# A change to a kernel

A Trainium2 kernel in raw Bass. Each change is traced through the code before it is run; then its result is given, and at the end why.

## The inputs

The reference program's inputs, by name, type and shape:

~~~text
x: float32 [32, 96, 32, 32]
L0_conv_ln1_w: float32 [96]
L0_conv_ln1_b: float32 [96]
L0_conv_ln2_w: float32 [96]
L0_conv_ln2_b: float32 [96]
L0_conv_in_proj_w: float32 [384, 96]
L0_conv_conv_f_w: float32 [192, 1, 4]
L0_conv_conv_f_b: float32 [192]
L0_conv_xproj_f_w: float32 [38, 192]
L0_conv_dtproj_f_w: float32 [192, 6]
L0_conv_dtproj_f_b: float32 [192]
L0_conv_A_f_log: float32 [192, 16]
L0_conv_D_f: float32 [192]
L0_conv_conv_b_w: float32 [192, 1, 4]
L0_conv_conv_b_b: float32 [192]
L0_conv_xproj_b_w: float32 [38, 192]
L0_conv_dtproj_b_w: float32 [192, 6]
L0_conv_dtproj_b_b: float32 [192]
L0_conv_A_b_log: float32 [192, 16]
L0_conv_D_b: float32 [192]
L0_conv_out_proj_w: float32 [96, 192]
L0_conv_dw1_w: float32 [96, 1, 3, 3, 3]
L0_conv_dw1_b: float32 [96]
L0_conv_pw1_w: float32 [384, 96]
L0_conv_pw1_b: float32 [384]
L0_conv_dw2_w: float32 [384, 1, 3, 3, 3]
L0_conv_dw2_b: float32 [384]
L0_conv_pw2_w: float32 [96, 384]
L0_conv_pw2_b: float32 [96]
L1_conv_W_in: float32 [96, 384]
L1_conv_b_in: float32 [384]
L1_conv_w_dw: float32 [192, 1, 3, 3]
L1_conv_b_dw: float32 [192]
L1_conv_A_log: float32 [768, 16]
L1_conv_Dp: float32 [768]
L1_conv_W_x: float32 [768, 38]
L1_conv_W_delta: float32 [6, 768]
L1_conv_b_delta: float32 [768]
L1_conv_ln_g: float32 [192]
L1_conv_ln_b: float32 [192]
L1_conv_W_out: float32 [192, 96]
L2_attn_w1: float32 [192, 96]
L2_attn_bn1_gamma: float32 [192]
L2_attn_bn1_beta: float32 [192]
L2_attn_bn1_mean: float32 [192]
L2_attn_bn1_var: float32 [192]
L2_attn_r: float32 [192, 192]
L2_attn_i: float32 [192, 192]
L2_attn_rb: float32 [192]
L2_attn_ib: float32 [192]
L2_attn_w2: float32 [96, 192]
L2_attn_bn2_gamma: float32 [96]
L2_attn_bn2_beta: float32 [96]
L2_attn_bn2_mean: float32 [96]
L2_attn_bn2_var: float32 [96]
L2_ffn_W1: float32 [384, 96]
L2_ffn_b1: float32 [384]
L2_ffn_W2: float32 [96, 384]
L2_ffn_b2: float32 [96]
L3_attn_w1: float32 [192, 96]
L3_attn_bn1_gamma: float32 [192]
L3_attn_bn1_beta: float32 [192]
L3_attn_bn1_mean: float32 [192]
L3_attn_bn1_var: float32 [192]
L3_attn_r: float32 [192, 192]
L3_attn_i: float32 [192, 192]
L3_attn_rb: float32 [192]
L3_attn_ib: float32 [192]
L3_attn_w2: float32 [96, 192]
L3_attn_bn2_gamma: float32 [96]
L3_attn_bn2_beta: float32 [96]
L3_attn_bn2_mean: float32 [96]
L3_attn_bn2_var: float32 [96]
L3_ffn_W1: float32 [384, 96]
L3_ffn_b1: float32 [384]
L3_ffn_W2: float32 [96, 384]
L3_ffn_b2: float32 [96]
~~~

## The kernel

This version passes the check below. Parts that the changes do not touch are left out, as marked.

~~~python
from contextlib import ExitStack
import numpy as np
import concourse.bass as bass
from concourse import mybir
F32 = mybir.dt.float32
F16 = mybir.dt.float16
BF16 = mybir.dt.bfloat16
F8 = mybir.dt.float8e5
ALU = mybir.AluOpType
ACT = mybir.ActivationFunctionType
AX = mybir.AxisListType
IMAGES, C, HW, SIDE = 32, 96, 1024, 32
HALF = 512
FRAMES = 8
SEQS = IMAGES // FRAMES
DI = 192
DLOW, DHIGH = 128, 64
N = 16
RANK = 6
XD = 2 * N + RANK
HID = 384
PAD = 3
LEAD = 32
HALVES = (slice(0, HALF), slice(HALF, HW))
def nth(k):
    return k + 1 + LEAD
def one(ap, i):
    return ap[bass.ds(i, 1)].rearrange("a p n -> (a p) n")
# ... lines 29 to 31 left out
    def sb(self, name, shape, dt=F32):
        return self.stack.enter_context(self.nc.sbuf_tensor(f"{self.stage}_{name}", shape, dt))
    def ps(self, name, shape, dt=F32):
        return self.stack.enter_context(self.nc.psum_tensor(f"{self.stage}_{name}", shape, dt))
    def dma_sem(self, name):
        self.taken.append(self.stack.enter_context(self.nc.semaphore(f"{self.stage}_{name}")))
        return self.taken[-1]
    def step_sems(self, *names):
        dma, made = list(self.taken), [self.dma_sem(name) for name in names]
        with self.nc.Block() as block:
            @block.sync
            def _(sp):
                for s in dma + made:
                    sp.sem_clear(s)
                for s in made:
                    sp.sem_inc(s, LEAD)
        return made
def load_all(sp, sem, pairs):
    for dst, src in pairs:
        sp.dma_start(dst, src).then_inc(sem, 16)
UNROLL = 4
def turns(eng, turn, before, after):
    for k in range(-before, UNROLL):
        turn(k, k % UNROLL)
    with eng.Fori(1, IMAGES // UNROLL - 1) as i:
        for s in range(UNROLL):
            turn(i * UNROLL + s, s)
    for k in range(IMAGES - UNROLL, IMAGES + after):
        turn(k, k % UNROLL)
def there(k):
    return not isinstance(k, int) or 0 <= k < IMAGES
# ... lines 63 to 91 left out
        s_w, s_pad = r.dma_sem("w"), r.dma_sem("pad")
        s_in = [r.dma_sem(f"in{s}") for s in range(2)]
        s_out = [r.dma_sem(f"out{q}") for q in range(4)]
        mean, cent, sqr, var, lnv, rstd, scl, xnd, proj, evac, const = r.step_sems(
            "mean", "cent", "sqr", "var", "lnv", "rstd", "scl", "xnd", "proj", "evac", "const")
        consts = [(avg[:, :], w["avg"]), (lnw[:, :], w["ln1_w"]), (lnb[:, :], w["ln1_b"]), (wt[:, :], w["in_proj"])]
        ready = 16 * len(consts)
        with nc.Block() as block:
            @block.sync
            def _(sp):
                load_all(sp, s_w, consts)
                sp.wait_ge(const, nth(0))
                for q in range(SEQS):
                    for h in range(2):
                        rows = xmp[q, h * C:(h + 1) * C, :]
                        sp.dma_start(rows[:, 0:PAD], zero[:, 0:PAD]).then_inc(s_pad, 16)
                        sp.dma_start(rows[:, PAD + FRAMES * HW:], zero[:, PAD:]).then_inc(s_pad, 16)
                with sp.Fori(0, FRAMES) as c:
                    for j in range(SEQS):
                        k = c * SEQS + j
                        sp.wait_ge(cent, nth(k - 2))
                        sp.dma_start(xin[:, j % 2, :], one(x, FRAMES * j + c)).then_inc(s_in[j % 2], 16)
                sp.wait_ge(s_pad, 16 * 4 * SEQS)
# ... lines 115 to 199 left out
        dts = r.sb("dts", [XD, 2, HW])
        rest = r.sb("rest", [2 * N, 2, HW])
        parts = r.sb("parts", [2 * N, 2, 3, HW], BF16)
        xs, ab, ln, dl = (r.sb(n, [128, 2, HW]) for n in ("xs", "ab", "ln", "dl"))
        cw = r.sb("cw", [128, 3, 5]); wx = r.sb("wx", [128, 3, XD])
        wd = r.sb("wd", [XD, DI]); bd = r.sb("bd", [128, 3])
        px = r.ps("px", [XD, 2, HW]); pd = r.ps("pd", [128, 2, HW])
        s_w = r.dma_sem("w")
        s_in = [r.dma_sem(f"in{p}") for p in range(2)]
        s_u = [r.dma_sem(f"u{p}") for p in range(2)]
        s_bc = [r.dma_sem(f"bc{h}") for h in range(2)]
        s_dl = [r.dma_sem(f"dl{q}") for q in range(2)]
        taps, conv, silu, xd, hi, dtc, res, mid, lo, dtm, outd, absd, expd, lnd, sumd, passed = r.step_sems(
            "taps", "conv", "silu", "xd", "hi", "dtc", "res", "mid", "lo", "dtm", "outd", "absd", "expd", "lnd", "sumd", "passed")
        consts = [(cw[:, :, :], w["cw"]), (wx[:, :, :], w["wx"]), (wd[2 * N:XD, :], w["wd"]), (bd[:, :], w["bd"])]
        ready = 16 * len(consts)
# ... lines 216 to 220 left out
            def _(sp):
                load_all(sp, s_w, consts)
                with sp.Fori(0, FRAMES) as c:
                    at = sp.snap((7 - c) * HW + PAD if back else c * HW)
                    for p in range(2):
                        k = c * 2 + p
                        sp.wait_ge(conv, nth(k - 2))
                        sp.sem_inc(passed, 1)
                        for h in range(2):
                            sp.dma_start(xb[:, p, h, 0:HW + PAD], xmp[2 * p + h, 0:DLOW, bass.ds(at, HW + PAD)])\
                              .then_inc(s_in[p], 16)
                            sp.dma_start(xb[64 * h:64 * h + 64, p, 2, 0:HW + PAD],
                                         xmp[2 * p + h, DLOW:DI, bass.ds(at, HW + PAD)]).then_inc(s_in[p], 16)
# ... lines 234 to 353 left out
        dl, u, du = (r.sb(n, [128, 3, HW]) for n in ("dl", "u", "du"))
# ... lines 355 to 358 left out
        yo = r.sb("yo", [128, 2, HW])
        a = r.sb("a", [128, kinds, N]); dd = r.sb("dd", [128, kinds])
        st = r.sb("st", [128, 3, N])
        selt = r.sb("sel", [6 * N, N, 128], BF16); idt = r.sb("id", [128, 128])
        pb = r.ps("pb", [128, HW]); pc = r.ps("pc", [128, 2, HW]); py = r.ps("py", [128, HW])
        s_w = r.dma_sem("w")
        s_in = [r.dma_sem(f"in{s}") for s in range(3)]
        s_y = [r.dma_sem(f"y{s}") for s in range(2)]
        aexp, anegd, bmm, bcp, cmm, expd, dud, dbud, scan, kept, hcd, ymm, fin, cleared = r.step_sems(
            "aexp", "aneg", "bmm", "bcp", "cmm", "expd", "dud", "dbud", "scan", "kept", "hcd", "ymm", "fin", "cleared")
        consts = [(a[:, :, :], alog), (dd[:, :], skip), (selt[:, :, :], sel), (idt[:, :], ident)]
        ready = 16 * len(consts)
# ... lines 371 to 374 left out
            def _(sp):
                load_all(sp, s_w, consts)
                with sp.Fori(0, outer) as g, sp.Fori(0, inner) as i:
                    turn = sp.snap(g * inner + i)
                    for t in range(UN):
                        m = turn * UN + t
                        sp.wait_ge(fin, nth(m - 3))
                        srcs = loads(g, i, t)
                        sp.dma_start(dl[:, t % 3, :], srcs[0]).then_inc(s_in[t % 3], 16)
                        sp.dma_start(u[:, t % 3, :], srcs[1]).then_inc(s_in[t % 3], 16)
                        for half in range(2):
                            sp.dma_start(bc[3 * N * half:3 * N * (half + 1), t % 3, :, :], srcs[2 + half])\
                              .then_inc(s_in[t % 3], 16)
# ... lines 388 to 537 left out
        wo = r.sb("wo", [128, 2, C])
        po = r.ps("po", [C, 2, HW]); pm = r.ps("pm", [C, 2, HW])
        s_w = r.dma_sem("w")
        s_in = [r.dma_sem(f"in{s}") for s in range(2)]
        s_xm = [r.dma_sem(f"xm{s}") for s in range(2)]
        s_n = [r.dma_sem(f"n{s}") for s in range(2)]
        const, ysum, gate, proj, resid, mean, cent, sqr, var, lnv, rstd, scl, xnd, passed = r.step_sems(
            "const", "ysum", "gate", "proj", "resid", "mean", "cent", "sqr", "var", "lnv", "rstd", "scl", "xnd", "passed")
        consts = [(avg[:, :], w["avg"]), (lnw[:, :], w["ln2_w"]), (lnb[:, :], w["ln2_b"]), (wo[:, 0, :], w["wo"][0:DLOW, :]),
                  (wo[0:DHIGH, 1, :], w["wo"][DLOW:DI, :])]
        ready = 16 * len(consts)
        parts = ((0, slice(0, DLOW)), (1, slice(0, DHIGH)))
# ... lines 550 to 664 left out
def depthwise(nc, stage, rows, src, dst, taps_w, bias, ident, tiles, volumes, turns, deep, func):
    order = [(0, 0, 0)] + [(0, y, x) for y in (-1, 0, 1) for x in (-1, 0, 1) if (y, x) != (0, 0)]
# ... lines 667 to 682 left out
    for i, (f, _) in enumerate(plan):
        last[f] = i
    with ExitStack() as stack:
# ... lines 686 to 691 left out
        s_w = r.dma_sem("w")
        s_in = [r.dma_sem(f"in{v}") for v in range(volumes)]
        s_out = [r.dma_sem(f"out{f}") for f in range(4)]
        dg, pet, seeded, tapd, done, *framed = r.step_sems("dg", "pet", "seeded", "tapd", "done", "framed0", "framed1")
        consts = [(wt[:, :, :], taps_w), (bt[:, :], bias), (idt[:, :], ident)]
        ready = 16 * len(consts)
        TAPS = len(plan)
        with nc.Block() as block:
            @block.sync
            def _(sp):
                load_all(sp, s_w, consts)
                with sp.Fori(0, turns) as i:
                    for v in range(volumes):
                        for parity in range(2):
                            sp.wait_ge(framed[parity], nth(i * (volumes * FRAMES // 2) + (v - volumes) * (FRAMES // 2) + FRAMES // 2 - 1))
                        sp.dma_start(vol[:, v, :, :], src(i, v)).then_inc(s_in[v], 16)
# ... lines 708 to 754 left out
            def _(dve):
# ... lines 756 to 760 left out
                with dve.Fori(0, turns) as i:
                    for v in range(volumes):
                        dve.wait_ge(s_in[v], i * 16 + 16)
                        seen = {}
                        for n, (f, (z, y, x)) in enumerate(plan):
# ... lines 766 to 771 left out
                            ys, xs = span(y, 0, SIDE), span(x, 0, SIDE)
# ... lines 773 to 783 left out
def l0_expand(nc, g1, w, hid):
    TILES = HID // 128
    with ExitStack() as stack:
# ... lines 787 to 790 left out
        s_w = r.dma_sem("w")
        s_in = [r.dma_sem(f"in{s}") for s in range(2)]
        s_out = [r.dma_sem(f"out{t}") for t in range(TILES)]
        proj, evac = r.step_sems("proj", "evac")
        consts = [(wt[:, :], w["pw1"]), (bt[:, :], w["pw1_b"])]
        with nc.Block() as block:
            @block.sync
            def _(sp):
                load_all(sp, s_w, consts)
                with sp.Fori(0, IMAGES // 2) as i:
                    for s in range(2):
                        k = i * 2 + s
                        sp.wait_ge(proj, nth(k * TILES - 2 * TILES + TILES - 1))
                        sp.dma_start(g[:, s, :], one(g1, k)).then_inc(s_in[s], 16)
            @block.tensor
            def _(pe):
                pe.wait_ge(s_w, 16 * len(consts))
                with pe.Fori(0, IMAGES // 2) as i:
                    for s in range(2):
                        pe.wait_ge(s_in[s], i * 16 + 16)
                        for t in range(TILES):
                            q = i * 2 * TILES + s * TILES + t
                            pe.wait_ge(evac, nth(q - 2))
                            for hs in HALVES:
                                mm = pe.matmul(pp[:, (s * TILES + t) % 2, hs], wt[:, t * 128:(t + 1) * 128], g[:, s, hs],
                                               start=True, stop=True)
                            mm.then_inc(proj, 1)
            @block.scalar
            def _(act):
                act.wait_ge(s_w, 16 * len(consts))
                with act.Fori(0, IMAGES // 2) as i:
                    for s in range(2):
                        for t in range(TILES):
                            q = i * 2 * TILES + s * TILES + t
                            act.wait_ge(proj, nth(q))
                            act.wait_ge(s_out[t], i * 32 + s * 16)
                            act.activation(out[:, t, :], pp[:, (s * TILES + t) % 2, :], ACT.Identity,
                                           bias=bt[:, t:t + 1]).then_inc(evac, 1)
                            act.wait_ge(evac, nth(q))
                            act.dma_start(one(hid[:, t], i * 2 + s), out[:, t, :]).then_inc(s_out[t], 16)
                for t in range(TILES):
                    act.wait_ge(s_out[t], 16 * IMAGES)
def l1_in_proj(nc, g2, xm, w, x0, xx, zs):
    TILES = HID // 128
    OUTS = ((0, 128), (128, 128), (256, 128), (384, 64))
    with ExitStack() as stack:
# ... lines 837 to 843 left out
        s_w = r.dma_sem("w")
        s_in = [r.dma_sem(f"in{s}") for s in range(2)]
        s_x = [r.dma_sem(f"x{s}") for s in range(2)]
        s_out = [r.dma_sem(f"out{q}") for q in range(4)]
        const, back, resid, summed, mean, neg, cent, sqd, var, lnv, rstd, xnd, proj, evac = r.step_sems(
            "const", "back", "resid", "summed", "mean", "neg", "cent", "sqd", "var", "lnv", "rstd", "xnd", "proj", "evac")
        consts = [(w2[:, :, :], w["pw2"]), (b2[:, :], w["pw2_b"]), (grp[:, :], w["grp"]), (wi[:, :], w["W_in"]),
                  (bi[:, :], w["b_in"])]
        ready = 16 * len(consts)
        SUM, NEG, SS, LNV, RSTD = range(5)
        with nc.Block() as block:
            @block.sync
            def _(sp):
                load_all(sp, s_w, consts)
                with sp.Fori(0, IMAGES // 2) as i:
                    for s in range(2):
                        k = i * 2 + s
                        sp.wait_ge(resid, nth(k - 2))
                        sp.dma_start(g[:, s, :, :], g2[bass.ds(k, 1)].rearrange("a t p n -> p (a t) n")).then_inc(s_in[s], 16)
                        sp.dma_start(xin[:, s, :], one(xm, k)).then_inc(s_in[s], 16)
            @block.vector
            def _(dve):
                dve.memset(eps[:, :], 1e-5).then_inc(const, 1)
                dve.wait_ge(s_w, ready)
                with dve.Fori(0, IMAGES // 2) as i:
                    for s in range(2):
                        k = i * 2 + s
                        dve.wait_ge(back, nth(k))
                        dve.wait_ge(s_x[s], i * 16)
                        dve.wait_ge(cent, nth(k - 2))
                        dve.scalar_tensor_tensor(out=xo[:, s, :], in0=po[:, :], scalar=b2[:, 0:1], in1=xin[:, s, :],
                                                 op0=ALU.add, op1=ALU.add).then_inc(resid, 1)
                    for s in range(2):
                        k = i * 2 + s
                        dve.wait_ge(mean, nth(k))
                        dve.tensor_scalar(stats[:, s, NEG:NEG + 1], pg[:, s, 0:1], -1.0, None, ALU.mult).then_inc(neg, 1)
# ... lines 880 to 909 left out
            def _(act):
                act.wait_ge(s_w, ready)
                act.wait_ge(const, nth(0))
                with act.Fori(0, IMAGES // 2) as i:
# ... lines 914 to 919 left out
                    for s in range(2):
# ... lines 921 to 923 left out
                        act.activation(xc[:, s, :], xo[:, s, :], ACT.Identity, bias=stats[:, s, NEG:NEG + 1]).then_inc(cent, 1)
# ... lines 925 to 927 left out
                    for s in range(2):
                        k = i * 2 + s
                        act.wait_ge(var, nth(k))
                        act.activation(stats[:, s, LNV:LNV + 1], pg[:, s, 0:1], ACT.Ln, bias=eps[:, 0:1]).then_inc(lnv, 1)
                    for s in range(2):
                        k = i * 2 + s
                        act.wait_ge(lnv, nth(k))
                        act.activation(stats[:, s, RSTD:RSTD + 1], stats[:, s, LNV:LNV + 1], ACT.Exp, scale=-0.5).then_inc(rstd, 1)
                        act.wait_ge(rstd, nth(k))
                        act.activation(xc[:, s, :], xc[:, s, :], ACT.Copy, scale=stats[:, s, RSTD:RSTD + 1]).then_inc(xnd, 1)
                    for s in range(2):
                        k = i * 2 + s
                        for q, (_, m) in enumerate(OUTS):
                            act.wait_ge(proj, nth(4 * k + q))
                            act.wait_ge(s_out[q], i * 32 + s * 16)
                            act.activation(out[0:m, q, :], pp[0:m, q % 2, :], ACT.Identity if q < 2 else ACT.Silu,
                                           bias=bi[0:m, q:q + 1]).then_inc(evac, 1)
                            act.wait_ge(evac, nth(4 * k + q))
                            dst = (one(xx[:, q], k) if q < 2 else
                                   one(zs[:, 0:DLOW, :] if q == 2 else zs[:, DLOW:DI, :], k))
                            act.dma_start(dst, out[0:m, q, :]).then_inc(s_out[q], 16)
                for s in range(2):
# ... lines 950 to 1085 stand in the diff
    with ExitStack() as stack:
        r = Room(nc, "l1s", stack)
        dl, du = (r.sb(n, [128, 2, HT, HW]) for n in ("dl", "du"))
# ... lines 1089 to 1093 left out
        yo = r.sb("yo", [128, 2, HW])
        a = r.sb("a", [128, T, N]); dd = r.sb("dd", [128, T]); dsum = r.sb("dsum", [128, len(OUTS)])
        selt = r.sb("sel", [3 * N, N, 128], BF16); idt = r.sb("id", [128, 128])
        pb = r.ps("pb", [128, HW]); pc = r.ps("pc", [128, HW]); py = r.ps("py", [128, 2, HW])
        s_w = r.dma_sem("w")
        s_in = [r.dma_sem(f"in{s}") for s in range(2)]
        s_y = [r.dma_sem(f"y{s}") for s in range(2)]
        aexp, anegd, skipd, bmm, bcp, cmm, ccp, expd, dud, dbud, scan, hcd, ymm, fin = r.step_sems(
            "aexp", "aneg", "skipd", "bmm", "bcp", "cmm", "ccp", "expd", "dud", "dbud", "scan", "hcd", "ymm", "fin")
        consts = [(a[:, :, :], alog), (dd[:, :], skip), (selt[:, :, :], sel), (idt[:, :], ident)]
# ... lines 1104 to 1109 stand in the diff
                load_all(sp, s_w, consts)
                with sp.Fori(0, IMAGES) as b:
                    for half in range(2):
                        sp.wait_ge(fin, nth((b - 1) * 4 + half * 2 + 1))
                        sp.dma_start(bc[:, half, :, :], bcs[bass.ds(b, 1)].rearrange("b q p n l -> (b p n) q l"))\
# ... lines 1115 to 1122 stand in the diff
                    first = pool.snap(b * STEPS)
                    for s in range(STEPS):
                        half, n, j = s // HALF_STEPS, s % HALF_STEPS // HT, s % HT
                        rnd = s // HT
                        if n == 0:
                            pool.wait_ge(dud, nth(b * T + half * HT + j))
                        if j == 0:
                            pool.wait_ge(bcp, nth(b * ROUNDS + rnd))
                        pool.wait_ge(scan, nth(first + s - 3))
                        pool.tensor_tensor(dbu[:, s % 3, :], du[:, half, j, :], bb[:, rnd % 3, :], ALU.mult)\
                            .then_inc(dbud, 1)
            @block.tensor
            def _(pe):
                pe.wait_ge(s_w, ready)
# ... lines 1137 to 1173 left out
            def _(dve):
                dve.wait_ge(s_w, ready)
                dve.wait_ge(aexp, nth(0))
                dve.tensor_scalar(a[:, :, :], a[:, :, :], -1.0, None, ALU.mult).then_inc(anegd, 1)
                for o, tiles in enumerate(OUTS):
                    if len(tiles) == 2:
                        dve.tensor_tensor(dsum[:, o:o + 1], dd[:, tiles[0]:tiles[0] + 1], dd[:, tiles[1]:tiles[1] + 1],
                                          ALU.add).then_inc(skipd, 1)
                    else:
                        dve.tensor_copy(dsum[:, o:o + 1], dd[:, tiles[0]:tiles[0] + 1]).then_inc(skipd, 1)
                dve.wait_ge(skipd, nth(len(OUTS) - 1))
                with dve.Fori(0, IMAGES) as b:
                    first = dve.snap(b * STEPS)
# ... lines 1187 to 1193 stand in the diff
                        if s % HT == 0:
                            dve.wait_ge(ccp, nth(b * ROUNDS + rnd))
                        dve.wait_ge(scan, nth(first + s))
                        dve.wait_ge(ymm, nth(first + s - 3))
                        dve.tensor_tensor(pr[:, s % 3, :], h[:, s % 3, :], cc[:, rnd % 2, :], ALU.mult).then_inc(hcd, 1)
                    def finish(o):
# ... lines 1200 to 1206 stand in the diff
                    for s in range(STEPS):
                        dve.wait_ge(expd, nth(first + s))
                        dve.wait_ge(dbud, nth(first + s))
                        dve.wait_ge(hcd, nth(first + s - 3))
                        dve.tensor_tensor_scan(h[:, s % 3, :], da[:, s % 3, :], dbu[:, s % 3, :], 0.0,
                                               ALU.mult, ALU.add).then_inc(scan, 1)
# ... lines 1213 to 1222 left out
            def _(act):
                act.wait_ge(s_w, ready)
                act.activation(a[:, :, :], a[:, :, :], ACT.Exp).then_inc(aexp, 1)
                act.wait_ge(anegd, nth(0))
                with act.Fori(0, IMAGES) as b:
                    first = act.snap(b * STEPS)
                    def copy_b(rnd):
                        act.wait_ge(bmm, nth(b * ROUNDS + rnd))
                        act.wait_ge(dbud, nth(first + HT * (rnd - 2) - 1))
                        act.activation(bb[:, rnd % 3, :], pb[:, :], ACT.Copy).then_inc(bcp, 1)
# ... lines 1233 to 1258 left out
def l1_out_proj(nc, x0, ys, zs, w, x1):
    with ExitStack() as stack:
# ... lines 1261 to 1266 left out
        wo = r.sb("wo", [128, 2, C])
        po = r.ps("po", [C, 2, HW]); pm = r.ps("pm", [128, 2, HW])
        s_w = r.dma_sem("w")
        s_in = [r.dma_sem(f"in{s}") for s in range(2)]
        s_x = [r.dma_sem(f"x{s}") for s in range(2)]
        const, added, ysum, mean, cent, sqr, var, lnv, rstd, scl, gate, proj, resid = r.step_sems(
            "const", "added", "ysum", "mean", "cent", "sqr", "var", "lnv", "rstd", "scl", "gate", "proj", "resid")
        consts = [(avg[:, :], w["avg192"]), (lg[:, :], w["ln_g"]), (lb[:, :], w["ln_b"]), (wo[:, 0, :], w["wo"][0:DLOW, :]),
                  (wo[0:DHIGH, 1, :], w["wo"][DLOW:DI, :])]
        ready = 16 * len(consts)
        def tiles(s):
            return ((0, slice(0, DLOW), ya[:, s], za[:, s], sa[:, s]), (1, slice(0, DHIGH), yb[:, s], zb[:, s], sb_[:, s]))
# ... lines 1279 to 1381 left out
def attention(nc, stage, t_in, w, t_out):
# ... lines 1383 to 1385 left out
    with ExitStack() as stack:
# ... lines 1387 to 1394 left out
        xs, xd = (r.sb(n, [H2, 2, 2, HALF]) for n in ("xs", "xd"))
# ... lines 1396 to 1406 left out
        s_w = r.dma_sem("w")
        s_in = [r.dma_sem(f"in{s}") for s in range(UNROLL)]
# ... lines 1409 to 1413 left out
        consts = [(avg[:, :], w["avg"]), (w1[:, :], w["w1"]), (w2[:, :, :], w["w2"]), (pick[:, :, :], w["pick"]),
                  (bn1[:, :, :], w["bn1"]), (bn2[:, :], w["bn2"]), (cplx[:, :, :], w["cplx"]), (fe[:, :, :, :], w["fe"]),
                  (fo[:, :, :], w["fo"]), (ie[:, :, :, :], w["ie"]), (io[:, :, :, :], w["io"])]
        ready = 16 * len(consts)
        GAMMA, BETA, MEAN, VAR = range(4)
        FOLDS = 8
        with nc.Block() as block:
            @block.sync
            def _(sp):
                load_all(sp, s_w, consts)
                stream(sp, t_in, xin, s_in, t_out, xo, s_x, resid, passed)
# ... lines 1425 to 1551 left out
            def _(dve):
# ... lines 1553 to 1571 left out
                def turn(k, s):
# ... lines 1573 to 1634 left out
def quant_ffn(nc, stage, t_in, w, t_out):
    TILES = HID // 128
    with ExitStack() as stack:
# ... lines 1638 to 1649 left out
        s_w = r.dma_sem("w")
        s_in = [r.dma_sem(f"in{s}") for s in range(UNROLL)]
        s_x = [r.dma_sem(f"x{s}") for s in range(2)]
        (const, mean, cent, sqr, var, lnv, rstd, xnd, mm1, ev1, bias1, cast, castd, mm2, ev2, bias2, resid, passed) = r.step_sems(
            "const", "mean", "cent", "sqr", "var", "lnv", "rstd", "xnd", "mm1", "ev1", "bias1", "cast", "castd", "mm2",
            "ev2", "bias2", "resid", "passed")
        consts = [(avg[:, :], w["avg"]), (w1[:, :], w["W1"]), (w2[:, :, :], w["W2"]), (b1[:, :], w["b1"]), (b2[:, :], w["b2"])]
        ready = 16 * len(consts)
        ON_POOL = 2
        with nc.Block() as block:
            @block.sync
            def _(sp):
                load_all(sp, s_w, consts)
                stream(sp, t_in, xin, s_in, t_out, xo, s_x, resid, passed)
            @block.gpsimd
            def _(pool):
                def turn(k, s):
                    if there(k):
                        for t in range(ON_POOL):
                            pool.wait_ge(bias1, nth(TILES * k + t))
                            pool.wait_ge(mm2, nth(k - 2))
                            pool.sem_inc(passed, 1)
                            pool.tensor_copy(h8[:, s % 2, t, :], z16[:, s % 2, t, :], saturate=False).then_inc(cast, 1)
                turns(pool, turn, 2, 1)
            @block.vector
            def _(dve):
                dve.memset(eps[:, :], 1e-5).then_inc(const, 1)
                dve.wait_ge(s_w, ready)
# ... lines 1678 to 1683 left out
                def turn(k, s):
                    def add_bias(t):
                        dve.wait_ge(ev1, nth(TILES * k + t))
                        dve.wait_ge(cast, nth(ON_POOL * (k - 2) + min(t, ON_POOL - 1)))
# ... lines 1688 to 1699 stand in the diff
                        dve.wait_ge(mm1, nth(TILES * (k - 1) + TILES - 1))
                        dve.sem_inc(passed, 1)
                        dve.tensor_tensor(x8[:, p, :], xc[:, p, :], sq[:, p, :], ALU.mult, saturate=False).then_inc(xnd, 1)
                    if there(k):
                        add_bias(1)
                        add_bias(2)
                        dve.wait_ge(bias1, nth(TILES * k + 2))
                        dve.wait_ge(mm2, nth(k - 2))
                        dve.sem_inc(passed, 1)
                        dve.tensor_copy(h8[:, s % 2, 2, :], z16[:, s % 2, 2, :], saturate=False).then_inc(castd, 1)
                    if there(k - 1):
                        p = (s - 1) % 2
                        dve.wait_ge(ev2, nth(k - 1))
                        dve.tensor_scalar(p16[:, p, :], o16[:, p, :], b2[:, 0:1], None, ALU.add).then_inc(bias2, 1)
                        dve.wait_ge(bias2, nth(k - 1))
                        dve.wait_ge(s_x[p], (k - 1 - p) * 8)
                        dve.tensor_tensor(xo[:, p, :], xin[:, (s - 1) % UNROLL, :], p16[:, p, :], ALU.add).then_inc(resid, 1)
                turns(dve, turn, 2, 1)
            @block.tensor
            def _(pe):
                pe.wait_ge(s_w, ready)
                pe.wait_ge(const, nth(6))
                def turn(k, s):
                    def hidden(t):
                        pe.wait_ge(xnd, nth(k))
                        pe.wait_ge(ev1, nth(TILES * k + t - 2))
                        pe.sem_inc(passed, 1)
# ... lines 1727 to 1758 left out
            def _(act):
                act.wait_ge(const, nth(0))
                def turn(k, s):
# ... lines 1762 to 1785 left out
def build(nc, x, w, out):
    def dram(name, shape, dt=F32):
        return nc.dram_tensor(name, shape, dt).ap()
    units = (2 * FRAMES * 3, 128, HW)
    parts = (IMAGES, 2, 3, N, HW)
# ... lines 1791 to 1793 left out
    for back in (False, True):
        d = "b" if back else "f"
        us, dls, ys = (dram(f"l0{n}{d}", units) for n in ("us", "dls", "ys"))
        bcs = dram(f"l0bcs{d}", parts, BF16)
        ws = {n: w[f"{n}_{d}"] for n in ("cw", "wx", "wd", "bd", "alog", "skip")}
# ... lines 1799 to 1809 left out
    hid, g2 = (dram(n, (IMAGES, 3, 128, HW)) for n in ("hid", "g2"))
    l0_expand(nc, g1, w, hid)
    depthwise(nc, "dw2", 128, lambda i, v: hid[bass.ds(i * FRAMES, FRAMES), v].rearrange("b p n -> p b n"),
              lambda i, v, f: one(g2[:, v], i * FRAMES + f),
              w["dw2"], w["dw2_b"], w["ident"], 3, 3, 4, True, ACT.Gelu)
    x0, x1 = (dram(n, (IMAGES, C, HW)) for n in ("x0", "x1"))
    xx, u1 = (dram(n, (IMAGES, 2, 128, HW)) for n in ("xx", "u1"))
    z1 = dram("z1", (IMAGES, DI, HW))
    l1_in_proj(nc, g2, xm, w, x0, xx, z1)
# ... lines 1819 to 1829 stand in the diff
        own = {n[:-2]: ap for n, ap in w.items() if n.endswith(f"_{layer}")} | {n: w[n] for n in ("avg", "fe", "fo", "ie", "io", "pick")}
        mixed = dram(f"mixed{layer}", (IMAGES, C, HW))
        attention(nc, f"att{layer}", now, own, mixed)
        after = out if layer == 3 else dram("t2", (IMAGES, C, HW))
# ... lines 1834 to 1838 left out
    for half in range(2):
# ... lines 1840 to 1860 left out
def arranged(v):
    f = np.float32
    cat = np.concatenate
    def column(a):
        return a.reshape(-1, 1)
    def tiles(a, n):
        return a.reshape(n, 128, *a.shape[1:]).swapaxes(0, 1)
# ... lines 1868 to 1874 left out
    for d in "fb":
        taps = cat([v[f"L0_conv_conv_{d}_w"].reshape(DI, 4), column(v[f"L0_conv_conv_{d}_b"])], 1)
        wx = bc_first(v[f"L0_conv_xproj_{d}_w"].T)
# ... lines 1878 to 1890 left out
    w["pw2"] = tiles(v["L0_conv_pw2_w"].T, 3)
    w["pw2_b"] = column(v["L0_conv_pw2_b"])
    def twice(a):
        return tiles(cat([a, a[DLOW:]]), 2)
    half = cat([np.r_[0:DLOW], np.r_[DI:DI + DLOW], np.r_[DLOW:DI, DI + DLOW:2 * DI]])
    order = cat([half, half + 2 * DI])
    wi, bi = v["L1_conv_W_in"], v["L1_conv_b_in"]
    w["W_in"] = cat([wi[:, :DI], wi[:, DLOW:DI], wi[:, DI:]], 1)
    w["b_in"] = cat([bi[:DI], bi[DLOW:DI], bi[DI:], np.zeros(64, f)]).reshape(4, 128).T
# ... lines 1900 to 1907 stand in the diff
    w["wo_1"] = v["L1_conv_W_out"]
    for layer in (2, 3):
        a, b = f"L{layer}_attn_", f"L{layer}_ffn_"
        def chunks(c):
            return c.reshape(2, C).T
        def norm(p):
            return np.stack([v[a + p + q] for q in ("_gamma", "_beta", "_mean", "_var")])
        w[f"w1_{layer}"] = cat([v[a + "w1"].T, np.ones((1, DI), f)])
        w[f"w2_{layer}"] = v[a + "w2"].T.reshape(2, C, C).swapaxes(0, 1)
# ... lines 1917 to 1941 left out
~~~

## The check

Each version is built for the chip and then run in the instruction-level simulator with its race detector on. The run must end, and the outputs must be finite and agree with the reference within bounds. A version can fail by a data race, a semaphore race, a deadlock, NaN or inf, wrong values, a read of memory that it has not written, or a refusal by the build. The simulator fills memory that was never written with NaN and refuses most reads of bytes that still belong to an earlier tile.

## Change 1, to the kernel above

~~~diff
--- before.py
+++ after.py
@@ -950,136 +950,147 @@
                     act.wait_ge(s_x[s], 16 * IMAGES // 2)
                 for q in range(4):
                     act.wait_ge(s_out[q], 16 * IMAGES)
-def l1_scan_inputs(nc, u1, w, us, dls, bcs):
+def l1_scan_inputs(nc, u1, w, dls, bcs):
     U_OF = (0, 0, 1, 2, 2, 3)
-    T = 6
+    T, GT = 6, 3
+    DT = slice(2 * N, XD + 1)
     with ExitStack() as stack:
         r = Room(nc, "l1p", stack)
         u = r.sb("u", [128, 2, 4, HW])
-        dts = r.sb("dts", [XD, 2, HW]); rest = r.sb("rest", [2 * N, 2, HW]); parts = r.sb("parts", [2 * N, 2, 3, HW], BF16)
-        xs, ab, ln, dl = (r.sb(n, [128, 2, HW]) for n in ("xs", "ab", "ln", "dl"))
-        wx = r.sb("wx", [128, T, XD]); wd = r.sb("wd", [XD, T, 128]); bd = r.sb("bd", [128, T])
-        px = r.ps("px", [XD, 2, HW]); pd = r.ps("pd", [128, 2, HW])
+        dts = r.sb("dts", [XD + 1, 2, HW]); rest = r.sb("rest", [2 * N, HW]); parts = r.sb("parts", [2 * N, 2, 3, HW], BF16)
+        ab, ln = (r.sb(n, [128, GT, HW]) for n in ("ab", "ln"))
+        dl = r.sb("dl", [128, T, HW])
+        wx = r.sb("wx", [128, T, XD]); wd = r.sb("wd", [XD + 1, T, 128])
+        px = r.ps("px", [XD, HW]); pd = r.ps("pd", [128, GT, HW])
         s_w = r.dma_sem("w")
         s_in = [r.dma_sem(f"in{s}") for s in range(2)]
-        s_u = [r.dma_sem(f"u{s}") for s in range(2)]
         s_bc = [r.dma_sem(f"bc{s}") for s in range(2)]
-        s_dl = [r.dma_sem(f"dl{s}") for s in range(2)]
-        flip, xd, hi, dtc, res, mid, lo, dtm, outd, absd, expd, lnd, sumd, passed = r.step_sems(
-            "flip", "xd", "hi", "dtc", "res", "mid", "lo", "dtm", "outd", "absd", "expd", "lnd", "sumd", "passed")
-        consts = [(wx[:, :, :], w["wx"]), (wd[2 * N:XD, :, :], w["wd"]), (bd[:, :], w["bd"])]
+        s_dl = [r.dma_sem(f"dl{g}") for g in range(2)]
+        const, flip, xd, hi, dtc, res, mid, lo, dtm, plus, absd, expd, lnd, sumd, passed = r.step_sems(
+            "const", "flip", "xd", "hi", "dtc", "res", "mid", "lo", "dtm", "plus", "absd", "expd", "lnd", "sumd", "passed")
+        consts = [(wx[:, :, :], w["wx"]), (wd[DT, :, :], w["wd"])]
         ready = 16 * len(consts)
+        groups = (range(GT), range(GT, T))
         with nc.Block() as block:
             @block.sync
             def _(sp):
                 load_all(sp, s_w, consts)
-                with sp.Fori(0, IMAGES // 2) as i:
-                    stored = sp.snap(i * 16)
-                    for s in range(2):
-                        k = i * 2 + s
-                        sp.wait_ge(s_u[s], stored)
+                def turn(k, s):
+                    if there(k + 2):
+                        sp.wait_ge(xd, nth(2 * k + 1))
                         sp.sem_inc(passed, 1)
-                        sp.wait_ge(xd, nth(k - 2))
+                        sp.dma_start(u[:, s % 2, 0:2, :], u1[bass.ds(k + 2, 1)].rearrange("a t p n -> p (a t) n"))\
+                          .then_inc(s_in[s % 2], 16)
+                    if there(k):
+                        for g, tiles in enumerate(groups):
+                            sp.wait_ge(sumd, nth(T * k + tiles[-1]))
+                            sp.sem_inc(passed, 1)
+                            sp.dma_start(dls[bass.ds(k, 1), GT * g:GT * g + GT].rearrange("a t p n -> p (a t) n"),
+                                         dl[:, GT * g:GT * g + GT, :]).then_inc(s_dl[g], 16)
+                    if there(k + 1):
+                        p = (s + 1) % 2
+                        sp.wait_ge(lo, nth(k + 1))
                         sp.sem_inc(passed, 1)
-                        sp.dma_start(u[:, s, 0:2, :], u1[bass.ds(k, 1)].rearrange("a t p n -> p (a t) n")).then_inc(s_in[s], 16)
+                        for q in range(2):
+                            dst = bcs[bass.ds(k + 1, 1), q].rearrange("a p n l -> n (a p) l")
+                            sp.dma_start(dst, parts[N * q:N * q + N, p, :, :]).then_inc(s_bc[p], 16)
+                turns(sp, turn, 2, 0)
+                for s in range(2):
+                    sp.wait_ge(s_bc[s], 32 * IMAGES // 2)
+                    sp.wait_ge(s_dl[s], 16 * IMAGES)
+            @block.gpsimd
+            def _(pool):
+                def turn(k, s):
+                    if there(k):
+                        for t in range(T):
+                            pool.wait_ge(lnd, nth(T * k + t))
+                            pool.tensor_tensor(dl[:, t, :], dl[:, t, :], ln[:, t % GT, :], ALU.add).then_inc(sumd, 1)
+                turns(pool, turn, 0, 0)
             @block.vector
             def _(dve):
-                dve.wait_ge(s_w, ready)
-                with dve.Fori(0, IMAGES // 2) as i:
-                    for s in range(2):
-                        k = i * 2 + s
-                        dve.wait_ge(hi, nth(k))
-                        dve.wait_ge(lo, nth(k - 2))
-                        dve.tensor_tensor(rest[:, s, :], px[0:2 * N, s, :], parts[:, s, 0, :], ALU.subtract).then_inc(res, 1)
-                        dve.wait_ge(mid, nth(k))
-                        dve.tensor_tensor(parts[:, s, 2, :], rest[:, s, :], parts[:, s, 1, :], ALU.subtract).then_inc(lo, 1)
-                    for s in range(2):
-                        for t0 in range(0, T, 2):
-                            for t in (t0, t0 + 1):
-                                q, qs = (i * 2 + s) * T + t, t % 2
-                                dve.wait_ge(outd, nth(q))
-                                dve.wait_ge(expd, nth(q - 2))
-                                dve.scalar_tensor_tensor(out=ab[:, qs, :], in0=xs[:, qs, :], scalar=-1.0, in1=xs[:, qs, :],
-                                                         op0=ALU.mult, op1=ALU.min).then_inc(absd, 1)
-                            for t in (t0, t0 + 1):
-                                q, qs = (i * 2 + s) * T + t, t % 2
-                                dve.wait_ge(lnd, nth(q))
-                                dve.wait_ge(s_dl[qs], i * 96 + s * 48 + t // 2 * 16)
-                                dve.scalar_tensor_tensor(out=dl[:, qs, :], in0=xs[:, qs, :], scalar=0.0,
-                                                         in1=ln[:, qs, :], op0=ALU.max, op1=ALU.add).then_inc(sumd, 1)
+                dve.memset(dts[DT, :, :], 1.0).then_inc(const, 1)
+                def turn(k, s):
+                    def minus_abs(g):
+                        if there(k):
+                            dve.wait_ge(s_dl[g], k * 16)
+                            for t in groups[g]:
+                                dve.wait_ge(dtm, nth(T * k + t))
+                                dve.tensor_scalar(dl[:, t, :], pd[:, t % GT, :], 0.0, None, ALU.max).then_inc(plus, 1)
+                            for t in groups[g]:
+                                dve.wait_ge(plus, nth(T * k + t))
+                                dve.wait_ge(expd, nth(T * k + t - GT))
+                                dve.scalar_tensor_tensor(out=ab[:, t % GT, :], in0=dl[:, t, :], scalar=-2.0,
+                                                         in1=pd[:, t % GT, :], op0=ALU.mult, op1=ALU.add).then_inc(absd, 1)
+                    minus_abs(0)
+                    if there(k + 1):
+                        p = (s + 1) % 2
+                        dve.wait_ge(hi, nth(k + 1))
+                        dve.wait_ge(lo, nth(k))
+                        dve.tensor_tensor(rest[:, :], px[0:2 * N, :], parts[:, p, 0, :], ALU.subtract).then_inc(res, 1)
+                    minus_abs(1)
+                    if there(k + 1):
+                        dve.wait_ge(mid, nth(k + 1))
+                        dve.tensor_tensor(parts[:, p, 2, :], rest[:, :], parts[:, p, 1, :], ALU.subtract).then_inc(lo, 1)
+                turns(dve, turn, 1, 0)
             @block.tensor
             def _(pe):
                 pe.wait_ge(s_w, ready)
-                with pe.Fori(0, IMAGES // 2) as i:
-                    for s in range(2):
-                        k = i * 2 + s
-                        pe.wait_ge(s_in[s], i * 16 + 16)
-                        pe.wait_ge(flip, nth(k))
-                        pe.wait_ge(res, nth(k - 2))
-                        pe.wait_ge(dtc, nth(k - 2))
-                        for hs in HALVES:
+                def turn(k, s):
+                    def project(half):
+                        if there(k + 1):
+                            p, hs = (s + 1) % 2, HALVES[half]
+                            if half == 0:
+                                pe.wait_ge(flip, nth(k + 1))
+                                pe.wait_ge(res, nth(k))
+                                pe.wait_ge(dtc, nth(k))
                             for t in range(T):
-                                mm = pe.matmul(px[:, s, hs], wx[:, t, :], u[:, s, U_OF[t], hs], start=(t == 0), stop=(t == T - 1))
-                        mm.then_inc(xd, 1)
-                    for s in range(2):
-                        for t in range(T):
-                            q, qs = (i * 2 + s) * T + t, t % 2
-                            pe.wait_ge(dtc, nth(i * 2 + s))
-                            pe.wait_ge(outd, nth(q - 2))
-                            for hs in HALVES:
-                                mm = pe.matmul(pd[:, qs, hs], wd[2 * N:XD, t, :], dts[2 * N:XD, s, hs], start=True, stop=True)
-                            mm.then_inc(dtm, 1)
+                                mm = pe.matmul(px[:, hs], wx[:, t, :], u[:, p, U_OF[t], hs], start=(t == 0), stop=(t == T - 1))
+                            mm.then_inc(xd, 1)
+                    def deltas(tiles):
+                        if there(k):
+                            pe.wait_ge(dtc, nth(k))
+                            for t in tiles:
+                                pe.wait_ge(absd, nth(T * k + t - GT))
+                                for hs in HALVES:
+                                    mm = pe.matmul(pd[:, t % GT, hs], wd[DT, t, :], dts[DT, s % 2, hs], start=True, stop=True)
+                                mm.then_inc(dtm, 1)
+                    project(0)
+                    deltas(groups[0])
+                    project(1)
+                    deltas(groups[1])
+                turns(pe, turn, 1, 0)
             @block.scalar
             def _(act):
                 act.wait_ge(s_w, ready)
-                with act.Fori(0, IMAGES // 2) as i:
-                    for s in range(2):
-                        k = i * 2 + s
-                        act.wait_ge(s_in[s], i * 16 + 16)
-                        act.wait_ge(xd, nth(k - 2))
-                        act.wait_ge(s_u[s], i * 16)
-                        act.activation(u[:, s, 2:4, :], u[:, s, 0:2, ::-1], ACT.Copy).then_inc(flip, 1)
-                        act.wait_ge(flip, nth(k))
-                        act.dma_start(us[bass.ds(k, 1)].rearrange("a t p n -> p (a t) n"), u[:, s, :, :]).then_inc(s_u[s], 16)
-                        act.wait_ge(xd, nth(k))
-                        act.wait_ge(s_bc[s], i * 32)
-                        act.activation(parts[:, s, 0, :], px[0:2 * N, s, :], ACT.Copy).then_inc(hi, 1)
-                        act.wait_ge(dtm, nth(T * (k - 2) + T - 1))
-                        act.activation(dts[2 * N:XD, s, :], px[2 * N:XD, s, :], ACT.Copy).then_inc(dtc, 1)
-                    for s in range(2):
-                        k = i * 2 + s
-                        act.wait_ge(res, nth(k))
-                        act.activation(parts[:, s, 1, :], rest[:, s, :], ACT.Copy).then_inc(mid, 1)
-                        act.wait_ge(lo, nth(k))
-                        act.wait_ge(mid, nth(k))
-                        for q in range(2):
-                            dst = bcs[bass.ds(k, 1), q].rearrange("a p n l -> n (a p) l")
-                            act.dma_start(dst, parts[N * q:N * q + N, s, :, :]).then_inc(s_bc[s], 16)
-                    for s in range(2):
-                        for t0 in range(0, T, 2):
-                            for t in (t0, t0 + 1):
-                                q, qs = (i * 2 + s) * T + t, t % 2
-                                act.wait_ge(dtm, nth(q))
-                                act.wait_ge(sumd, nth(q - 2))
-                                act.activation(xs[:, qs, :], pd[:, qs, :], ACT.Identity, bias=bd[:, t:t + 1]).then_inc(outd, 1)
-                            for t in (t0, t0 + 1):
-                                q, qs = (i * 2 + s) * T + t, t % 2
-                                act.wait_ge(absd, nth(q))
-                                act.wait_ge(sumd, nth(q - 2))
-                                act.activation(ln[:, qs, :], ab[:, qs, :], ACT.Exp).then_inc(expd, 1)
-                            for t in (t0, t0 + 1):
-                                q, qs = (i * 2 + s) * T + t, t % 2
-                                act.wait_ge(expd, nth(q))
-                                act.activation(ln[:, qs, :], ln[:, qs, :], ACT.Ln, bias=1.0).then_inc(lnd, 1)
-                            for t in (t0, t0 + 1):
-                                q, qs = (i * 2 + s) * T + t, t % 2
-                                act.wait_ge(sumd, nth(q))
-                                act.dma_start(one(dls[:, t], i * 2 + s), dl[:, qs, :]).then_inc(s_dl[qs], 16)
-                for s in range(2):
-                    act.wait_ge(s_u[s], 16 * IMAGES // 2)
-                    act.wait_ge(s_bc[s], 32 * IMAGES // 2)
-                    act.wait_ge(s_dl[s], 48 * IMAGES)
-def l1_scans(nc, dls, us, bcs, ys, alog, skip, sel, ident):
+                act.wait_ge(const, nth(0))
+                def turn(k, s):
+                    def log_term(tiles):
+                        if there(k):
+                            for t in tiles:
+                                act.wait_ge(absd, nth(T * k + t))
+                                act.wait_ge(sumd, nth(T * k + t - GT))
+                                act.activation(ln[:, t % GT, :], ab[:, t % GT, :], ACT.Exp).then_inc(expd, 1)
+                            for t in tiles:
+                                act.wait_ge(expd, nth(T * k + t))
+                                act.activation(ln[:, t % GT, :], ln[:, t % GT, :], ACT.Ln, bias=1.0).then_inc(lnd, 1)
+                    p = (s + 1) % 2
+                    log_term(groups[0])
+                    if there(k + 1):
+                        act.wait_ge(xd, nth(2 * (k + 1) + 1))
+                        act.wait_ge(dtm, nth(T * (k - 1) + T - 1))
+                        act.activation(dts[2 * N:XD, p, :], px[2 * N:XD, :], ACT.Copy).then_inc(dtc, 1)
+                        act.wait_ge(s_bc[p], (k + 1 - p) * 16)
+                        act.activation(parts[:, p, 0, :], px[0:2 * N, :], ACT.Copy).then_inc(hi, 1)
+                    if there(k + 2):
+                        act.wait_ge(s_in[s % 2], (k + 2 - s % 2) * 8 + 16)
+                        act.wait_ge(xd, nth(2 * k + 1))
+                        act.activation(u[:, s % 2, 2:4, :], u[:, s % 2, 0:2, ::-1], ACT.Copy).then_inc(flip, 1)
+                    if there(k + 1):
+                        act.wait_ge(res, nth(k + 1))
+                        act.activation(parts[:, p, 1, :], rest[:, :], ACT.Copy).then_inc(mid, 1)
+                    log_term(groups[1])
+                turns(act, turn, 2, 0)
+def l1_scans(nc, dls, u1, bcs, ys, alog, skip, sel, ident):
     T, HT = 6, 3
     STEPS, HALF_STEPS, ROUNDS = T * N, HT * N, 2 * N
     OUTS = ((0, 1), (2,), (3, 4), (5,))
@@ -1104,6 +1115,8 @@
         ready = 16 * len(consts)
         def loaded(eng, b, half):
             eng.wait_ge(s_in[half], b * 48 + 48)
+        def in_order(half, tile):
+            return u[:, half, tile, ::-1] if half else u[:, half, tile, :]
         with nc.Block() as block:
             @block.sync
             def _(sp):
@@ -1115,8 +1128,8 @@
                           .then_inc(s_in[half], 16)
                         sp.dma_start(dl[:, half, :, :], dls[bass.ds(b, 1), HT * half:HT * half + HT].rearrange(
                             "a t p n -> p (a t) n")).then_inc(s_in[half], 16)
-                        sp.dma_start(u[:, half, :, :], us[bass.ds(b, 1), 2 * half:2 * half + 2].rearrange(
-                            "a t p n -> p (a t) n")).then_inc(s_in[half], 16)
+                        sp.dma_start(u[:, half, :, :], u1[bass.ds(b, 1)].rearrange("a t p n -> p (a t) n"))\
+                          .then_inc(s_in[half], 16)
             @block.gpsimd
             def _(pool):
                 with pool.Fori(0, IMAGES) as b:
@@ -1187,7 +1200,7 @@
                     def times_u(half, j):
                         if j == 0:
                             loaded(dve, b, half)
-                        dve.tensor_tensor(du[:, half, j, :], dl[:, half, j, :], u[:, half, j // 2, :], ALU.mult)\
+                        dve.tensor_tensor(du[:, half, j, :], dl[:, half, j, :], in_order(half, j // 2), ALU.mult)\
                            .then_inc(dud, 1)
                     def times_c(s):
                         rnd = s // HT
@@ -1200,7 +1213,7 @@
                         half, j = o // 2, o % 2
                         dve.wait_ge(ymm, nth(first + half * HALF_STEPS + HALF_STEPS - 2 + j))
                         dve.wait_ge(s_y[j], b * 32 + half * 16)
-                        dve.scalar_tensor_tensor(out=yo[:, j, :], in0=u[:, half, j, :], scalar=dsum[:, o:o + 1],
+                        dve.scalar_tensor_tensor(out=yo[:, j, :], in0=in_order(half, j), scalar=dsum[:, o:o + 1],
                                                  in1=py[:, j, :], op0=ALU.mult, op1=ALU.add).then_inc(fin, 1)
                     for j in range(HT):
                         times_u(0, j)
@@ -1688,12 +1701,12 @@
                         dve.wait_ge(castd, nth(k - 2))
                         dve.tensor_scalar(z16[:, s % 2, t, :], y16[:, s % 2, t, :], b1[:, t:t + 1], 0.0, ALU.add, ALU.max)\
                            .then_inc(bias1, 1)
-                    if there(k):
-                        add_bias(0)
                     if there(k + 2):
                         p = s % 2
                         dve.wait_ge(mean, nth(k + 2))
                         dve.tensor_tensor(xc[:, p, :], xin[:, (s + 2) % UNROLL, :], pm[:, :], ALU.subtract).then_inc(cent, 1)
+                    if there(k):
+                        add_bias(0)
                     if there(k + 1):
                         p = (s + 1) % 2
                         dve.wait_ge(rstd, nth(k + 1))
@@ -1819,11 +1832,11 @@
     depthwise(nc, "l1dw", 128, lambda i, v: xx[bass.ds(i * FRAMES, FRAMES), v].rearrange("b p n -> p b n"),
               lambda i, v, f: one(u1[:, v], i * FRAMES + f),
               w["l1dw"], w["l1dw_b"], w["ident"], 2, 2, 4, False, ACT.Silu)
-    us1 = dram("us1", (IMAGES, 4, 128, HW)); bcs1 = dram("bcs1", parts, BF16)
+    bcs1 = dram("bcs1", parts, BF16)
     dls1 = dram("dls1", (IMAGES, 6, 128, HW)); ys1 = dram("ys1", (IMAGES, 4, 128, HW))
-    ws = {n: w[f"{n}_1"] for n in ("wx", "wd", "bd", "alog", "skip", "ln_g", "ln_b", "wo")} | {"avg192": w["avg192"]}
-    l1_scan_inputs(nc, u1, ws, us1, dls1, bcs1)
-    l1_scans(nc, dls1, us1, bcs1, ys1, ws["alog"], ws["skip"], w["sel1"], w["ident"])
+    ws = {n: w[f"{n}_1"] for n in ("wx", "wd", "alog", "skip", "ln_g", "ln_b", "wo")} | {"avg192": w["avg192"]}
+    l1_scan_inputs(nc, u1, ws, dls1, bcs1)
+    l1_scans(nc, dls1, u1, bcs1, ys1, ws["alog"], ws["skip"], w["sel1"], w["ident"])
     l1_out_proj(nc, x0, ys1, z1, ws, x1)
     now = x1
     for layer in (2, 3):
@@ -1900,8 +1913,7 @@
     w["l1dw"] = twice(v["L1_conv_w_dw"].reshape(DI, 9))
     w["l1dw_b"] = twice(v["L1_conv_b_dw"])
     w["wx_1"] = tiles(bc_first(v["L1_conv_W_x"])[order], 6)
-    w["wd_1"] = v["L1_conv_W_delta"][:, order].reshape(RANK, 6, 128)
-    w["bd_1"] = tiles(v["L1_conv_b_delta"][order], 6)
+    w["wd_1"] = cat([v["L1_conv_W_delta"], v["L1_conv_b_delta"][None]])[:, order].reshape(RANK + 1, 6, 128)
     w["alog_1"] = tiles(v["L1_conv_A_log"][order], 6)
     w["skip_1"] = tiles(v["L1_conv_Dp"][order], 6)
     w["ln_g_1"], w["ln_b_1"] = twice(v["L1_conv_ln_g"]), twice(v["L1_conv_ln_b"])
~~~

### Trace

1. The diff, hunk by hunk.
 - `l1_scan_inputs`: drops `us`, `xs`, `bd`. `dts`/`wd` gain row 38. `px` becomes [38,1024] and `pd` [128,3,1024]. `dl` holds six tiles, `rest` one slot. New semaphores are `const` and `plus`. Stores move to SP, the final add to GpSimd, and loops to `turns`.
 - `l1_scans`: loads `u1` for both halves, with `in_order` reversing half 1 in `times_u` and `finish`.
 - `quant_ffn`: `add_bias(0)` moves behind the `cent` block.
 - `build`/`arranged`: `us1` and `bd_1` go; `wd_1` gets the bias as a seventh row.

2. Space. PSUM: `px` takes 4 KiB (2 banks) and `pd` 12 KiB (6 banks), 16 KiB exactly, eight banks as before (8+8 KiB). SBUF per partition: u 32, dts 8, rest 4, parts 12, ab+ln 24, dl 24, wx+wd about 4 KiB, near 108 KiB. Both fit.

3. Shapes of the folded bias. `DT` is 32:39, seven rows. `wd_1` is (7,768) reordered to (7,6,128), matching `wd[DT, :, :]`. Who writes `dts` row 38? `dve.memset(dts[DT, :, :], 1.0)` writes rows 32–38 of both slots, starting at partition 32. ACT copies into 32:38 only after `act.wait_ge(const, nth(0))` (33 = 32+1). PE reads after `dtc`, hence after the memset. Both matmul operands start at 32. Rows 0–31 are never read.

4. Arithmetic. `dl = max(x,0)`, then `ab = -2*dl + x`: for x=3 it gives -3, for x=-3 it gives -3, so -|x|. `ln = ln(1+exp(-|x|))`, and GpSimd adds it to `dl`. That is the same softplus. The STT takes one PSUM input and one SBUF input, within the one-PSUM-input limit that the Trainium skill states for VectorE. GpSimd touches only SBUF.

5. `u` slots. SP's load of image k+2 waits `xd` nth(2k+1), both halves of image k. At k=-2 and -1 that is nth(-3)=30 and nth(-1)=32, met by LEAD=32. At k=0 it is 34, the second half of image 0. ACT's `s_in` targets are image 0: 16, image 1: (1-1)*8+16=16, image 2: 32; image 31 in slot 1: 256 = 16 loads × 16. `flip` also waits `xd` of image k before rewriting tiles 2:4. PE waits `flip`, which carries the load.

6. Single `px`. Could PE overwrite it while ACT or DVE reads? `project(0)` for k+1 waits `res` nth(k) and `dtc` nth(k); `res` follows `hi`. ACT starts after the second half's `xd`. Do ACT and DVE collide in one bank? DVE reads quadrant 0 after `hi`; ACT's earlier `dtc` read was in quadrant 1 and precedes `hi` in a strict FIFO queue. No other ACT read of `px` comes until the next projection, which waits `res`. Each half has its own bank and closes its accumulation group.

7. `pd`. PE writes slot t%3 after `absd` nth(6k+t-3). DVE's first read, in `plus`, precedes the STT, which waits `plus`, so `absd` covers both reads. ACT never reads `pd`. Across images, t=0 of image 1 waits `absd` of index 3, the right slot.

8. `dl`, `ab`, `ln`. DVE writes `dl` group g after `s_dl[g]` reaches 16k: 0 for image 0, 16 for image 1, 496 for image 31, all earlier stores. GpSimd's in-place add waits `lnd`, which follows `expd` and so `absd`, DVE's last read of that `dl` tile. SP stores after `sumd` of the group's last tile; the count includes all three increments. `ab` reuse waits `expd` three back; `ln` reuse waits `sumd` three back.

9. `rest`, `parts`, `dts`. `res` for k+1 waits `lo` nth(k), and `lo` waited `mid`, so both readers are done. ACT's `hi` for image m waits `s_bc` (m-p)*16: image 2 needs 32, two stores in slot 0; image 31 needs 480, fifteen pairs. The `lo` write follows `mid` and thereby `hi`. `dts` slot reuse waits `dtm` nth(6(k-1)+5), all deltas of k-1; at k=-1 this is nth(-7)=26, met.

10. Is there a wait cycle? Prologue: SP loads 0 and 1; ACT flips 0; PE projects 0; ACT makes `dtc`, `hi`, `flip(1)`; DVE `res(0)`; ACT `mid(0)`; DVE `lo(0)`; SP stores image 0's B/C. Turn 0: PE projects half 0 of image 1 and makes deltas 0–2; DVE gives `absd` 0–2; ACT gives `lnd` 0–2. PE projects half 1 and makes deltas 3–5. ACT takes `dtc(1)`, `hi(1)` and flips 2, whose load SP issues first in turn 0 on `xd(0)`. DVE gives `res(1)`, ACT `mid(1)`. DVE handles tiles 3–5 with `expd` 0–2 present, then ACT finishes its second group. SP stores both groups, freeing turn 1's `s_dl`≥16. A middle turn repeats this. At k=30 and 31, `there` removes loads, then projections; every removed producer's waiter is removed alike. SP ends on 512 for each `s_bc` and `s_dl`, 32×16 each.

11. Semaphore reuse across DMAs: a new increment of `s_in`, `s_dl` or `s_bc` follows the previous wait through `flip`/`xd`, `absd`/`sumd`, and `hi`/`lo`. The two B/C stores share one semaphore but only their full 32 is awaited.

12. `l1_scans`. Both halves receive two tiles of `u1`, still three DMAs and 48 per image. Old tiles 2 and 3 were tiles 0 and 1 reversed along n; `u[:, half, tile, ::-1]` reproduces that for `U_OF` 2,2,3 through j//2 = 0,0,1. A negative step was already used by the ACT copy. Reuse of `u` still goes through `fin`. Some neighbouring lines are left out, but the waits in the hunks are unchanged.

13. `quant_ffn`. Can `mean(k+2)` need `add_bias(0)` of k? `mm2(k)` cannot be the path, since it needs `castd(k)`, which was already behind `cent(k+2)`. `hidden` waits `ev1`, not `bias1`. The full PE and ACT orders are left out.
 Does `cent(k+2)` lose cover for `xc`? Formerly `ev1` of k implied `xnd(k)`. From k=1 on, its last DVE reader, `xnd(k)`, ran in turn k-1 before `add_bias(1)` and `add_bias(2)`, and DVE then waited `bias1` nth(3(k-1)+2). The Trainium skill calls the VectorE queue strict FIFO, so that later completion covers the read. ACT's `sqr` precedes `xnd` through `rstd`.

14. Weighing. No fault appears in the printed lines. The riskiest new access is DVE's write of `dl` in `minus_abs`, closed by `dve.wait_ge(s_dl[g], k * 16)`. The lesser doubt is the moved `cent`, whose PE partner is unseen. The forecast is a pass.

Verdict before the run: it passes the check (chance of passing: 85 in 100).

### Result

The version passed the check.

## Why change 1 passed

A near version was refused by the build:

~~~text
AssertionError: scalar_tensor_tensor: in0 and in1 cannot both be in PSUM; an instruction reads at most one non-scalar input from PSUM (copy one to SBUF first)
  line 1031, in _: turns(dve, turn, 1, 0)
  line 55, in turns: turn(k, k % UNROLL)
  line 1019, in turn: minus_abs(groups[0])
  line 1009, in minus_abs: dve.scalar_tensor_tensor(out=ab[:, t % GT, :], in0=pd[:, t % GT, :], scalar=-1.0,
~~~

From that version to this one (the hunks that bear on the fault; one other is left out):

~~~diff
--- before.py
+++ after.py
@@ -967,6 +967,6 @@
         s_bc = [r.dma_sem(f"bc{s}") for s in range(2)]
         s_dl = [r.dma_sem(f"dl{g}") for g in range(2)]
-        const, flip, xd, hi, dtc, res, mid, lo, dtm, absd, expd, lnd, sumd, passed = r.step_sems(
-            "const", "flip", "xd", "hi", "dtc", "res", "mid", "lo", "dtm", "absd", "expd", "lnd", "sumd", "passed")
+        const, flip, xd, hi, dtc, res, mid, lo, dtm, plus, absd, expd, lnd, sumd, passed = r.step_sems(
+            "const", "flip", "xd", "hi", "dtc", "res", "mid", "lo", "dtm", "plus", "absd", "expd", "lnd", "sumd", "passed")
         consts = [(wx[:, :, :], w["wx"]), (wd[DT, :, :], w["wd"])]
         ready = 16 * len(consts)
@@ -999,31 +999,34 @@
                     sp.wait_ge(s_bc[s], 32 * IMAGES // 2)
                     sp.wait_ge(s_dl[s], 16 * IMAGES)
+            @block.gpsimd
+            def _(pool):
+                def turn(k, s):
+                    if there(k):
+                        for t in range(T):
+                            pool.wait_ge(lnd, nth(T * k + t))
+                            pool.tensor_tensor(dl[:, t, :], dl[:, t, :], ln[:, t % GT, :], ALU.add).then_inc(sumd, 1)
+                turns(pool, turn, 0, 0)
             @block.vector
             def _(dve):
                 dve.memset(dts[DT, :, :], 1.0).then_inc(const, 1)
                 def turn(k, s):
-                    def minus_abs(tiles):
-                        for t in tiles:
-                            dve.wait_ge(dtm, nth(T * k + t))
-                            dve.wait_ge(expd, nth(T * k + t - GT))
-                            dve.scalar_tensor_tensor(out=ab[:, t % GT, :], in0=pd[:, t % GT, :], scalar=-1.0,
-                                                     in1=pd[:, t % GT, :], op0=ALU.mult, op1=ALU.min).then_inc(absd, 1)
-                    def total(g, tiles):
-                        dve.wait_ge(s_dl[g], k * 16)
-                        for t in tiles:
-                            dve.wait_ge(lnd, nth(T * k + t))
-                            dve.scalar_tensor_tensor(out=dl[:, t, :], in0=pd[:, t % GT, :], scalar=0.0,
-                                                     in1=ln[:, t % GT, :], op0=ALU.max, op1=ALU.add).then_inc(sumd, 1)
-                    p = (s + 1) % 2
-                    if there(k):
-                        minus_abs(groups[0])
-                        total(0, groups[0])
-                        minus_abs(groups[1])
+                    def minus_abs(g):
+                        if there(k):
+                            dve.wait_ge(s_dl[g], k * 16)
+                            for t in groups[g]:
+                                dve.wait_ge(dtm, nth(T * k + t))
+                                dve.tensor_scalar(dl[:, t, :], pd[:, t % GT, :], 0.0, None, ALU.max).then_inc(plus, 1)
+                            for t in groups[g]:
+                                dve.wait_ge(plus, nth(T * k + t))
+                                dve.wait_ge(expd, nth(T * k + t - GT))
+                                dve.scalar_tensor_tensor(out=ab[:, t % GT, :], in0=dl[:, t, :], scalar=-2.0,
+                                                         in1=pd[:, t % GT, :], op0=ALU.mult, op1=ALU.add).then_inc(absd, 1)
+                    minus_abs(0)
                     if there(k + 1):
+                        p = (s + 1) % 2
                         dve.wait_ge(hi, nth(k + 1))
                         dve.wait_ge(lo, nth(k))
                         dve.tensor_tensor(rest[:, :], px[0:2 * N, :], parts[:, p, 0, :], ALU.subtract).then_inc(res, 1)
-                    if there(k):
-                        total(1, groups[1])
+                    minus_abs(1)
                     if there(k + 1):
                         dve.wait_ge(mid, nth(k + 1))
@@ -1048,5 +1051,5 @@
                             pe.wait_ge(dtc, nth(k))
                             for t in tiles:
-                                pe.wait_ge(sumd, nth(T * k + t - GT))
+                                pe.wait_ge(absd, nth(T * k + t - GT))
                                 for hs in HALVES:
                                     mm = pe.matmul(pd[:, t % GT, hs], wd[DT, t, :], dts[DT, s % 2, hs], start=True, stop=True)
~~~

The easiest place to break was the -|x| step after `xs` was removed. In the starting kernel ACT first copied `pd` into `xs` in SBUF, so the `scalar_tensor_tensor` with `in0=xs` and `in1=xs` had no PSUM input.

The near version read the product directly: `in0=pd[:, t % GT, :]` and `in1=pd[:, t % GT, :]`. Its message names that instruction and states the deciding rule: at most one non-scalar PSUM input. The Trainium skill's PSUM page gives the same limit for VectorE and says trn2 reads a second such input as zeros without an error. By that page, the min would become min(-x, 0), wrong for negative x; not run on a chip.

The passing version writes max(x, 0) to SBUF with `dve.tensor_scalar(dl[:, t, :], pd[:, t % GT, :], 0.0, None, ALU.max)`. The next instruction uses `in0=dl[:, t, :]` with only `in1` in `pd`; -2·max(x, 0) + x equals -|x|. `dve.wait_ge(plus, nth(T * k + t))` orders the write before that read.

Since the last `pd` read is now this instruction, `pe.wait_ge(absd, nth(T * k + t - GT))` guards reuse: tile 3 waits for the first `absd`, 33. GpSimd's final add reads only SBUF.

The trace in hindsight. The forecast was right. Step 4 decided it: it checked the operands of the new `scalar_tensor_tensor`, found one in PSUM and one in SBUF, and verified the arithmetic at 3 and -3. Step 7 closed the reuse of `pd` through `absd`, and step 8 the in-place sum. Step 13 rested on left-out PE and ACT lines for `mm2` needing `castd` and for the `sqr` chain; step 12 noted left-out neighbours. The pass settles, for the simulator's run, the doubt about the moved `cent` and the rest of the schedule; it settles nothing about the chip.

To carry over. When a change removes an SBUF copy and lets a VectorE instruction read matmul output in place, count its tensor inputs in PSUM: two uses of the same tile count as two. Then move the PSUM slot's reuse wait to its new last reader.
